# Rescheduling of the ScalarE and VectorE instruction streams of a two-layer graph kernel: magnitudes, PSUM evacuation, first relu, splits and layer-norm steps

A Trainium2 kernel in raw Bass, reviewed for correctness before it was run.

## The reference

~~~python
import numpy as np
import jax
import jax.numpy as jnp
def _softmax(x, axis=-1):
    return jax.nn.softmax(x, axis=axis)
def _gelu(x):
    return jax.nn.gelu(x, approximate=True)
def _silu(x):
    return jax.nn.silu(x)
def _sigmoid(x):
    return jax.nn.sigmoid(x)
def _layernorm(x, axis=-1, eps=1e-05):
    m = jnp.mean(x, axis=axis, keepdims=True)
    v = jnp.var(x, axis=axis, keepdims=True)
    return (x - m) / jnp.sqrt(v + eps)
def _scatter_add(tgt, idx, src, axis=0):
    return tgt.at[idx].add(src)
def _segment_sum(src, seg, n):
    return jax.ops.segment_sum(src, seg, n)
kernel_name = 'mk_adj_resnorm_d2_adj_r2_579776'
def setup_inputs(seed: int=0):
    np.random.seed(seed)
    _w = jnp.asarray
    def _rec_inputs():
        import jax
        import jax.numpy as jnp
        _gk = jax.random.key(seed)
        x = 7.22e-05 + 1 * jax.random.normal(jax.random.fold_in(_gk, 1), (8, 1024, 256), jnp.float32)
        _w = (1.0 + jnp.arange(1024, dtype=jnp.float32)) ** (-0.5)
        _w = _w / _w.mean()
        _pij = jnp.clip(0.0078125 * _w[:, None] * _w[None, :], 0.0, 1.0)
        _a = jax.random.uniform(jax.random.fold_in(_gk, 2), (8, 1024, 1024)) < _pij
        _a = jnp.logical_or(_a, jnp.swapaxes(_a, -1, -2))
        _a = jnp.logical_or(_a, jnp.eye(1024, dtype=bool))
        _af = _a.astype(jnp.float32)
        _af = _af * jax.random.uniform(jax.random.fold_in(_gk, 3), (8, 1024, 1024), jnp.float32, 0.05, 1)
        adj = _af
        return (x, adj)
    x, adj = _rec_inputs()
    def _L0_gnn_setup():
        import jax, jax.numpy as jnp
        import numpy as np
        key = jax.random.key(seed)
        k1, k2, k3 = jax.random.split(key, 3)
        B, N, F, D = (8, 1024, 256, 256)
        x = jax.random.normal(k1, (B, N, F), dtype=jnp.float32)
        a = jax.random.uniform(k2, (B, N, N), dtype=jnp.float32)
        kernel = jax.random.normal(k3, (F, D), dtype=jnp.float32) * (1.0 / np.sqrt(F))
        return {'x': x, 'a': a, 'kernel': kernel}
    _L0_gnn_all = _L0_gnn_setup()
    _L0_gnn_in = {k: v for k, v in _L0_gnn_all.items() if k in ('kernel',)}
    del _L0_gnn_all
    def _L1_gnn_setup():
        import jax, jax.numpy as jnp
        import numpy as np
        EPS = 1e-06
        key = jax.random.key(seed)
        k1, k2, k3 = jax.random.split(key, 3)
        B, N, F, O = (8, 2048, 256, 256)
        x = jax.random.normal(k1, (B, N, F), dtype=jnp.float32)
        adj = jax.random.uniform(k2, (B, N, N), dtype=jnp.float32)
        W = jax.random.normal(k3, (O, 2 * F), dtype=jnp.float32) * (1.0 / np.sqrt(2 * F))
        return {'x': x, 'adj': adj, 'W': W}
    _L1_gnn_all = _L1_gnn_setup()
    _L1_gnn_in = {k: v for k, v in _L1_gnn_all.items() if k in ('W',)}
    del _L1_gnn_all
    return {'x': x, 'adj': adj, 'L0_gnn_kernel': _L0_gnn_in['kernel'], 'L1_gnn_W': _L1_gnn_in['W']}
def reference(x, adj, L0_gnn_kernel, L1_gnn_W):
    import jax
    import jax.numpy as jnp
    def _L0_gnn_ref(x, a, kernel):
        import jax, jax.numpy as jnp
        import numpy as np
        t = jnp.einsum('bnm,bmf->bnf', a, x)
        out = jnp.einsum('bnf,fd->bnd', t, kernel)
        out = jax.nn.relu(out)
        mask = (jnp.sum((x != 0).astype(jnp.float32), axis=-1, keepdims=True) > 0).astype(jnp.float32)
        return out * mask
    def _L1_gnn_ref(x, adj, W):
        import jax, jax.numpy as jnp
        import numpy as np
        EPS = 1e-06
        deg = jnp.sum(adj, axis=-1, keepdims=True)
        agg = jnp.einsum('bij,bjf->bif', adj, x) / jnp.maximum(deg, EPS)
        cat = jnp.concatenate([x, agg], axis=2)
        out = jnp.einsum('bnf,of->bno', cat, W)
        return jax.nn.relu(out)
    x = _layernorm(x + _L0_gnn_ref(x, adj, L0_gnn_kernel), axis=-1)
    x = _layernorm(x + _L1_gnn_ref(x, adj, L1_gnn_W), axis=-1)
    return x
_drawn_inputs = setup_inputs
def setup_inputs(seed=0):
    import zlib
    import numpy as np
    out = dict(_drawn_inputs(seed))
    spreads = {}
    factors = {}
    for name, (base, spread) in spreads.items():
        noise = np.random.default_rng([zlib.crc32(name.encode()), seed]).standard_normal(out[name].shape)
        drawn = base * np.exp(spread * noise) if base else spread * noise
        out[name] = jnp.asarray(drawn.astype(out[name].dtype))
    for name, factor in factors.items():
        out[name] = (out[name] * factor).astype(out[name].dtype)
    return out
~~~

## The kernel before

This version passed the check below.

~~~python
import concourse.bass as bass
from concourse import mybir
from contextlib import ExitStack
P = 128
def graph_layers(nc: bass.Bass, adjt: bass.AP, x: bass.AP, xt: bass.AP, k0: bass.AP, w1: bass.AP, out: bass.AP):
    fp32, fp16, bf16, u32 = mybir.dt.float32, mybir.dt.float16, mybir.dt.bfloat16, mybir.dt.uint32
    ALU = mybir.AluOpType
    ACT = mybir.ActivationFunctionType
    AX = mybir.AxisListType
    B, T = adjt.shape[0], adjt.shape[1]
    F = x.shape[3]
    FT = F // P
    N = T * P
    LN_EPS = 1e-5
    DEG_EPS = 1e-6
    TOP = 2.0 ** 14
    LEAST = 2.0 ** -59
    EXPONENT = 0x7F800000
    Y_DOWN = 2.0 ** -23
    X1_UP = 2.0 ** 11
    Z_DOWN = 2.0 ** -19
    HALF = T // 2
    AHEAD = 3
    ROWS = [(0,), (1, 2), (3, 4), (5, 6), (7,)] + [()] * 3
    MAGS = [(0, 1), (2,), (3,), (4,), (5,), (6,), (7,), ()]
    Y_AFTER = [(), (0,), (1,), (2,), (3,), (4, 5), (6, 7), ()]
    SPLITS = {1: 0, 3: 1, 5: 2}
    FIRST_SUMS = (0, 2, 3, 5)
    FIRST_MAXIMA = (1, 4, 6, 7)
    BEFORE = 4
    LATE = range(1, 4)
    ctx = ExitStack()
    with ctx:
        def sb(name, shape, dt=fp32):
            return ctx.enter_context(nc.sbuf_tensor(name, shape, dt))
        def ps(name, dt=fp32):
            return [ctx.enter_context(nc.psum_tensor(f"{name}{i}", [P, 512], dt)) for i in range(2)]
        def sem(name):
            return ctx.enter_context(nc.semaphore(name))
        adj_in = sb("adj_in", [P, T, T * P])
        adj_h, adj_l = sb("adj_h", [P, T, T * P], fp16), sb("adj_l", [P, T, T * P], fp16)
        x_in = sb("x_in", [P, T, F])
        xt_in = sb("xt_in", [P, FT, N])
        xt_h, xt_l = sb("xt_h", [P, FT, N], fp16), sb("xt_l", [P, FT, N], fp16)
        k_in, w_in = sb("k_in", [P, FT, F]), sb("w_in", [P, FT, 2 * F])
        k_h, k_l = sb("k_h", [P, FT, F], fp16), sb("k_l", [P, FT, F], fp16)
        w_h, w_l = sb("w_h", [P, FT, 2 * F], fp16), sb("w_l", [P, FT, 2 * F], fp16)
        ident = sb("ident", [P, P], fp16)
        y_h, y_l = sb("y_h", [P, T, F], fp16), sb("y_l", [P, T, F], fp16)
        z_h, z_l = sb("z_h", [P, T, F + 2], fp16), sb("z_l", [P, T, F], fp16)
        rel = sb("rel", [P, 2, F])
        pre0 = sb("pre0", [P, T, F])
        x1 = sb("x1", [P, T, F])
        x1_h, x1_l = sb("x1_h", [P, T, F], fp16), sb("x1_l", [P, T, F], fp16)
        x1t = sb("x1t", [P, 2, 2, FT, P], fp16)
        u = sb("u", [P, T, F])
        v = sb("v", [P, 2, F])
        pre1 = sb("pre1", [P, 2, F])
        res = sb("res", [P, T, F])
        stats = sb("stats", [P, 2, T, 6])
        moments = sb("moments", [P, 2, T, 2])
        std = sb("std", [P, 2, T])
        rstd = sb("rstd", [P, 2, T])
        eps0, eps1 = sb("eps0", [P, 1]), sb("eps1", [P, 1])
        root_first = sb("root_first", [P, 1])
        deg = sb("deg", [P, T])
        rdeg = sb("rdeg", [P, T])
        OF_X, OF_A, OF_W, OF_K = 0, 1, T + 1, T + 2
        mag, top, power, rec, scale, inv = (sb(n, [P, T + 3]) for n in ("mag", "top", "power", "rec", "scale", "inv"))
        def of(tile, first, count=1):
            return tile[:, first:first + count]
        x_s, k_s, w_s = of(scale, OF_X), of(scale, OF_K), of(scale, OF_W)
        deg_least = sb("deg_least", [P, T])
        abs_out = sb("abs_out", [P, 2, T * P], bf16)
        abs_quarter = sb("abs_quarter", [P, N // 2], bf16)
        abs_row = sb("abs_row", [P, 2, F], bf16)
        deg_q, deg_qe = sb("deg_q", [P, 1]), sb("deg_qe", [P, 1])
        row_mag, mask, unmask = sb("row_mag", [P, T]), sb("mask", [P, T]), sb("unmask", [P, T])
        xt_mag, xk_inv = sb("xt_mag", [P, 2 * FT]), sb("xk_inv", [P, 1])
        agg_inv = sb("agg_inv", [P, T])
        agg_ps, uz_ps, y_ps = ps("agg_ps"), ps("uz_ps"), ps("y_ps")
        def x_half(tile, half):
            return tile[:, :, half * N // 2:(half + 1) * N // 2]
        def is_first(b):
            return isinstance(b, int) and b == 0
        def y_banks(b):
            return y_ps + uz_ps
        tr_ps = [ctx.enter_context(nc.psum_tensor(f"tr_ps{i}", [P, 1024], fp16)) for i in range(2)]
        adj_loaded = [sem(f"adj_loaded{i}") for i in range(T)]
        x_loaded, xt_loaded, k_loaded, w_loaded = (sem(f"{n}_loaded") for n in ("x", "xt", "k", "w"))
        xt0_loaded = [sem(f"xt0_loaded{k}") for k in range(FT)]
        stored = [sem(f"stored{i}") for i in range(2)]
        ident_zero, consts = sem("ident_zero"), sem("consts")
        top_ready = sem("top_ready")
        stats_seen, mag_seen = sem("stats_seen"), sem("mag_seen")
        pre0_ready, x1l_ready = sem("pre0_ready"), sem("x1l_ready")
        y_done, agg0_done, agg1_done, tr_done, uz_done = (sem(f"{n}_done") for n in ("y", "agg0", "agg1", "tr", "uz"))
        adj_mag_ready, adjh_ready, xth_ready, kwh_ready = (sem(f"{n}_ready") for n in ("adj_mag", "adjh", "xth", "kwh"))
        yh_ready, zh_ready, u_ready, rel_ready = (sem(f"{n}_ready") for n in ("yh", "zh", "u", "rel"))
        xt_quarter_ready, row_mag_ready = sem("xt_quarter_ready"), sem("row_mag_ready")
        x1h_ready, x1t_ready = sem("x1h_ready"), sem("x1t_ready")
        std_ready = [sem(f"std{n}_ready") for n in range(2)]
        k_mag_ready, w_mag_ready, x_mag_ready = sem("k_mag_ready"), sem("w_mag_ready"), sem("x_mag_ready")
        xt_mag_ready, first_mag_ready = sem("xt_mag_ready"), sem("first_mag_ready")
        scale_step, scale_ready = sem("scale_step"), sem("scale_ready")
        mask_ready, agg_inv_ready, deg_least_ready = sem("mask_ready"), sem("agg_inv_ready"), sem("deg_least_ready")
        kwl_ready, xtl_ready, adjl_ready, yl_ready, zl_ready = (sem(f"{n}_ready") for n in ("kwl", "xtl", "adjl", "yl", "zl"))
        stats_ready = [sem(f"stats{n}_ready") for n in range(2)]
        moments_ready = [sem(f"moments{n}_ready") for n in range(2)]
        rstd_ready = [sem(f"rstd{n}_ready") for n in range(2)]
        x1_ready, deg_ready, rdeg_ready, agg1_free = sem("x1_ready"), sem("deg_ready"), sem("rdeg_ready"), sem("agg1_free")
        xk_inv_ready, unmask_ready, deg_q_ready = sem("xk_inv_ready"), sem("unmask_ready"), sem("deg_q_ready")
        pre1_ready, out_ready = sem("pre1_ready"), sem("out_ready")
        block = ctx.enter_context(nc.Block())
        @block.sync
        def _(sp):
            for h in range(2):
                sp.sem_inc(stored[h], 16)
            sp.dma_start(k_in[:], k0).then_inc(k_loaded, 16)
            for k in range(FT):
                sp.dma_start(xt_in[:, k], xt[0, :, k]).then_inc(xt0_loaded[k], 16)
            for i in range(T):
                sp.dma_start(adj_in[:, i], adjt[0, i]).then_inc(adj_loaded[i], 16)
            sp.dma_start(w_in[:], w1).then_inc(w_loaded, 16)
            sp.dma_start(x_in[:], x[0]).then_inc(x_loaded, 16)
            def load_adj(b, i):
                sp.wait_ge(adjl_ready, (b - 1) * T + i + 1)
                sp.dma_start(adj_in[:, i], adjt[b, i]).then_inc(adj_loaded[i], 16)
            def store_last(b):
                sp.wait_ge(out_ready, (b + 1) * T)
                sp.dma_start(out[b, :, HALF:T], res[:, HALF:T]).then_inc(stored[1], 16)
            def body(b, more):
                sp.wait_ge(xtl_ready, (b + 1) * 2)
                sp.dma_start(xt_in[:], xt[b + 1]).then_inc(xt_loaded, 16)
                for i in range(AHEAD, T):
                    load_adj(b + 1, i)
                sp.wait_ge(pre0_ready, (b + 1) * T)
                sp.dma_start(x_in[:], x[b + 1]).then_inc(x_loaded, 16)
                if more:
                    for i in range(AHEAD):
                        load_adj(b + 2, i)
                store_last(b)
            for i in range(AHEAD):
                load_adj(1, i)
            with sp.Fori(0, B - 2) as b:
                body(b, True)
            body(B - 2, False)
            store_last(B - 1)
            for h in range(2):
                sp.wait_ge(stored[h], 16 * (B + 1))
        @block.gpsimd
        def _(pool):
            nc.gpsimd.memset(ident[:], 0.0).then_inc(ident_zero, 1)
            nc.gpsimd.memset(z_h[:, :, F:F + 2], 1.0).then_inc(consts, 1)
            nc.gpsimd.memset(eps0[:], LN_EPS / X1_UP ** 2).then_inc(consts, 1)
            nc.gpsimd.memset(eps1[:], LN_EPS * X1_UP ** 2).then_inc(consts, 1)
            pool.wait_ge(ident_zero, 1)
            nc.gpsimd.affine_select(out=ident[:], in_=ident[:], compare_op=ALU.not_equal, fill=1.0, base=0,
                                    pattern=[[-1, P]], channel_multiplier=1).then_inc(consts, 1)
            def largest(first, count=1):
                pool.sem_inc(mag_seen, 1)
                nc.gpsimd.partition_all_reduce(of(top, first, count), of(mag, first, count), P,
                                               bass.bass_isa.ReduceOp.max).then_inc(top_ready, 1)
            def largest_data(b):
                pool.wait_ge(adj_mag_ready, (b - 1) * T + len(FIRST_SUMS) + T)
                pool.wait_ge(x_mag_ready, b + 1)
                largest(OF_X, 1 + T)
            def split_x1(b, i):
                pool.wait_ge(x1h_ready, b * T + i + 1)
                nc.gpsimd.tensor_tensor(x1_l[:, i], x1[:, i], x1_h[:, i], ALU.subtract).then_inc(x1l_ready, 1)
            def body(b, more):
                for i in range(T):
                    if more and i == T - 1:
                        largest_data(b + 1)
                    pool.wait_ge(rel_ready, b * T + i + 1)
                    nc.gpsimd.tensor_tensor(pre0[:, i], rel[:, i % 2], x_in[:, i], ALU.add).then_inc(pre0_ready, 1)
                    if i in LATE:
                        split_x1(b, i - 1)
                    if i + 1 not in LATE:
                        split_x1(b, i)
            pool.wait_ge(k_mag_ready, 1)
            largest(OF_K)
            pool.wait_ge(x_mag_ready, 1)
            largest(OF_X)
            pool.wait_ge(adj_mag_ready, sum(i < HALF for i in FIRST_SUMS))
            pool.wait_ge(first_mag_ready, sum(i < HALF for i in FIRST_MAXIMA))
            largest(OF_A, HALF)
            pool.wait_ge(adj_mag_ready, len(FIRST_SUMS))
            pool.wait_ge(first_mag_ready, len(FIRST_MAXIMA))
            pool.wait_ge(w_mag_ready, 1)
            largest(OF_A + HALF, HALF + 1)
            with pool.Fori(0, B - 1) as b:
                body(b, True)
            body(B - 1, False)
        @block.tensor
        def _(pe):
            def project_y(b, i):
                banks = y_banks(b)
                if not (is_first(b) and i < len(banks)):
                    pe.wait_ge(yl_ready, b * T + i + 1 - len(banks))
                if i % HALF == 0:
                    pe.wait_ge(xtl_ready, 2 * b + i // HALF + 1)
                passes = [(xt_h, k_h), (xt_h, k_l), (xt_l, k_h)]
                for k in range(FT):
                    for n, (a, r) in enumerate(passes):
                        last = nc.tensor.matmul(banks[i % len(banks)][:, 0:F], a[:, k, i * P:(i + 1) * P], r[:, k],
                                                start=(k == 0 and n == 0), stop=(k == FT - 1 and n == 2))
                last.then_inc(y_done, 1)
            def aggregate(i, high, low, wide, done, ks=range(T), parts_ready=None, count=0):
                for k in ks:
                    if parts_ready is not None:
                        pe.wait_ge(parts_ready, count + k + 1)
                    at = slice(k * P, (k + 1) * P)
                    nc.tensor.matmul(agg_ps[i % 2][:, 0:wide], adj_h[:, i, at], high[:, k, 0:wide],
                                     start=(k == 0), stop=False)
                    nc.tensor.matmul(agg_ps[i % 2][:, 0:F], adj_h[:, i, at], low[:, k, 0:F], start=False, stop=False)
                    last = nc.tensor.matmul(agg_ps[i % 2][:, 0:wide], adj_l[:, i, at], high[:, k, 0:wide],
                                            start=False, stop=(k == T - 1))
                if k == T - 1:
                    last.then_inc(done, 1)
            def transpose_x1(b, i):
                pe.wait_ge(x1l_ready, b * T + i + 1)
                for n, part in enumerate((x1_h, x1_l)):
                    for k in range(FT):
                        c = (n * FT + k) * P
                        last = nc.tensor.transpose(tr_ps[i % 2][:, c:c + P], part[:, i, k * P:(k + 1) * P], ident[:])
                last.then_inc(tr_done, 1)
            def project_uz(b, i):
                pe.wait_ge(x1t_ready, b * T + i + 1)
                if i == 0:
                    pe.wait_ge(kwl_ready, 2)
                if i >= 2:
                    pe.wait_ge(zl_ready, b * T + i - 1)
                passes = [(0, w_h), (0, w_l), (1, w_h)]
                for k in range(FT):
                    for n, (part, r) in enumerate(passes):
                        last = nc.tensor.matmul(uz_ps[i % 2][:], x1t[:, i % 2, part, k], r[:, k],
                                                start=(k == 0 and n == 0), stop=(k == FT - 1 and n == 2))
                last.then_inc(uz_done, 1)
            def layer0(b, i):
                pe.wait_ge(adjl_ready, b * T + i + 1)
                if i < 2:
                    pe.wait_ge(agg1_free, b * T + i + 1)
                else:
                    pe.wait_ge(rel_ready, b * T + i - 1)
                if i == 0:
                    aggregate(i, y_h, y_l, F, agg0_done, parts_ready=yl_ready, count=b * T)
                else:
                    aggregate(i, y_h, y_l, F, agg0_done)
            def part_of_layer1(b, i, first, end):
                aggregate(i, z_h, z_l, F + 1, agg1_done, range(first, end), parts_ready=zl_ready, count=b * T)
            def layer1(b, i):
                pe.wait_ge(agg1_free, b * T + i + 1)
                aggregate(i, z_h, z_l, F + 1, agg1_done)
            def body(b, more):
                for i in range(T):
                    layer0(b, i)
                    if i >= 2:
                        transpose_x1(b, i - 2)
                    if i >= 3:
                        project_uz(b, i - 3)
                transpose_x1(b, T - 2)
                pe.wait_ge(rel_ready, b * T + T - 1)
                part_of_layer1(b, 0, 0, 4)
                project_uz(b, T - 3)
                pe.wait_ge(rel_ready, b * T + T)
                part_of_layer1(b, 1, 0, 4)
                transpose_x1(b, T - 1)
                project_uz(b, T - 2)
                part_of_layer1(b, 0, 4, 5)
                part_of_layer1(b, 1, 4, 5)
                project_uz(b, T - 1)
                part_of_layer1(b, 0, 5, 7)
                part_of_layer1(b, 1, 5, 7)
                part_of_layer1(b, 0, 7, 8)
                part_of_layer1(b, 1, 7, 8)
                for i in range(1, T):
                    if i >= 2:
                        layer1(b, i)
                    if more:
                        for t in Y_AFTER[i]:
                            project_y(b + 1, t)
            pe.sem_inc(agg1_free, 2)
            pe.wait_ge(kwl_ready, 1)
            for i in range(T):
                project_y(0, i)
            pe.wait_ge(consts, 4)
            with pe.Fori(0, B - 1) as b:
                body(b, True)
            body(B - 1, False)
        @block.scalar
        def _(act):
            def magnitude(b, i, n, before):
                act.wait_ge(adj_loaded[i], 16 * (b + 1))
                if not (is_first(b) and n < 2):
                    act.wait_ge(adj_mag_ready, before + n - 1)
                nc.scalar.activation(abs_out[:, n % 2], adj_in[:, i], ACT.Abs, accum_out=of(mag, OF_A + i)).then_inc(adj_mag_ready, 1)
            def magnitude_first(i):
                magnitude(0, i, FIRST_SUMS.index(i), 0)
            def magnitude_next(b, i):
                magnitude(b, i, i, (b - 1) * T + len(FIRST_SUMS))
            def split_adj(b, i, first=False):
                if not first:
                    act.wait_ge(agg1_done, (b - 1) * T + i + 1)
                nc.scalar.activation(adj_h[:, i], adj_in[:, i], ACT.Copy, scale=of(scale, OF_A + i)).then_inc(adjh_ready, 1)
            def split_x(b, half):
                if half == 0 and not is_first(b):
                    act.wait_ge(scale_ready, BEFORE + b)
                    act.wait_ge(y_done, b * T)
                nc.scalar.activation(x_half(xt_h, half), x_half(xt_in, half), ACT.Copy, scale=x_s).then_inc(xth_ready, 1)
            def split_y(b, i):
                act.wait_ge(y_done, b * T + i + 1)
                nc.scalar.activation(y_h[:, i], y_banks(b)[i % len(y_banks(b))][:, 0:F], ACT.Copy, scale=Y_DOWN).then_inc(yh_ready, 1)
            def root(b, layer, i):
                act.wait_ge(moments_ready[layer], b * T + i + 1)
                nc.scalar.activation(std[:, layer, i:i + 1], moments[:, layer, i, 1:2], ACT.Sqrt,
                                     bias=(eps1 if layer else eps0)[:],
                                     scale=1.0 if layer else 1.0 / X1_UP ** 2).then_inc(std_ready[layer], 1)
            def split_x1(b, i):
                act.wait_ge(x1_ready, b * T + i + 1)
                nc.scalar.activation(x1_h[:, i], x1[:, i], ACT.Copy).then_inc(x1h_ready, 1)
            def row_sum(b, i):
                act.wait_ge(x_loaded, 16 * (b + 1))
                if not (is_first(b) and i < 2):
                    act.wait_ge(row_mag_ready, b * T + i - 1)
                nc.scalar.activation(abs_row[:, i % 2], x_in[:, i], ACT.Abs, accum_out=row_mag[:, i:i + 1]).then_inc(row_mag_ready, 1)
            def take_x1t(b, i):
                act.wait_ge(tr_done, b * T + i + 1)
                nc.scalar.activation(x1t[:, i % 2].rearrange("p a k m -> p (a k m)"), tr_ps[i % 2][:, 0:4 * P],
                                     ACT.Copy).then_inc(x1t_ready, 1)
            def take_uz(b, i):
                act.wait_ge(uz_done, b * T + i + 1)
                nc.scalar.activation(u[:, i], uz_ps[i % 2][:, 0:F], ACT.Copy, scale=of(inv, OF_W)).then_inc(u_ready, 1)
                nc.scalar.activation(z_h[:, i, 0:F], uz_ps[i % 2][:, F:2 * F], ACT.Copy, scale=Z_DOWN).then_inc(zh_ready, 1)
            def store_first(b):
                act.wait_ge(out_ready, b * T + HALF)
                act.dma_start(out[b, :, 0:HALF], res[:, 0:HALF]).then_inc(stored[0], 16)
            def body(b, more):
                for i in range(T):
                    act.wait_ge(agg0_done, b * T + i + 1)
                    if i == 0:
                        act.wait_ge(agg_inv_ready, b + 1)
                    nc.scalar.activation(rel[:, i % 2], agg_ps[i % 2][:, 0:F], ACT.Relu,
                                         scale=agg_inv[:, i:i + 1]).then_inc(rel_ready, 1)
                    if i in LATE:
                        split_x1(b, i - 1)
                    if i >= 2:
                        take_x1t(b, i - 2)
                    if i >= 3:
                        take_uz(b, i - 3)
                    if i:
                        root(b, 0, i)
                    if more:
                        for t in MAGS[i]:
                            magnitude_next(b + 1, t)
                    if i == 0:
                        root(b, 0, i)
                    if i == T - 1:
                        take_x1t(b, T - 2)
                    if i + 1 not in LATE:
                        split_x1(b, i)
                take_uz(b, T - 3)
                take_x1t(b, T - 1)
                if more:
                    split_x(b + 1, 0)
                take_uz(b, T - 2)
                if more:
                    split_x(b + 1, 1)
                take_uz(b, T - 1)
                for i in range(T):
                    if i >= 1:
                        root(b, 1, i - 1)
                    if more:
                        for t in Y_AFTER[i]:
                            split_y(b + 1, t)
                        split_adj(b + 1, i)
                        for t in ROWS[i]:
                            row_sum(b + 1, t)
                    if i == T - 2:
                        store_first(b)
                root(b, 1, T - 1)
            act.wait_ge(consts, 4)
            nc.scalar.activation(root_first[:], eps0[:], ACT.Sqrt)
            act.wait_ge(scale_ready, 1)
            nc.scalar.activation(k_h[:], k_in[:], ACT.Copy, scale=k_s).then_inc(kwh_ready, 1)
            act.wait_ge(xt0_loaded[FT - 1], 16)
            nc.scalar.activation(abs_quarter[:], xt_in[:, FT - 1, N // 2:N], ACT.Abs,
                                 accum_out=xt_mag[:, 2 * FT - 1:2 * FT]).then_inc(xt_quarter_ready, 1)
            magnitude_first(0)
            act.wait_ge(scale_ready, 2)
            split_x(0, 0)
            split_x(0, 1)
            magnitude_first(2)
            magnitude_first(3)
            split_y(0, 0)
            split_y(0, 1)
            act.wait_ge(scale_ready, 3)
            split_adj(0, 0, first=True)
            split_y(0, 2)
            split_y(0, 3)
            magnitude_first(5)
            split_y(0, 4)
            split_y(0, 5)
            split_adj(0, 1, first=True)
            split_y(0, 6)
            split_y(0, 7)
            split_adj(0, 2, first=True)
            split_adj(0, 3, first=True)
            for i in range(T):
                row_sum(0, i)
            act.wait_ge(scale_ready, BEFORE)
            nc.scalar.activation(w_h[:], w_in[:], ACT.Copy, scale=w_s).then_inc(kwh_ready, 1)
            for i in range(HALF, T):
                split_adj(0, i, first=True)
            with act.Fori(0, B - 1) as b:
                body(b, True)
            body(B - 1, False)
        @block.vector
        def _(dve):
            def link(ins, at):
                ins.then_inc(scale_step, 1)
                dve.wait_ge(scale_step, at)
            def scales(n, first, count=1):
                dve.wait_ge(top_ready, n + 1)
                t, p, r = (of(tile, first, count) for tile in (top, power, rec))
                at = n * STEPS
                link(nc.vector.tensor_scalar(r, t, LEAST, None, ALU.max), at + 1)
                link(nc.vector.tensor_scalar(p.bitcast(u32), r.bitcast(u32), EXPONENT, None, ALU.bitwise_and), at + 2)
                link(nc.vector.reciprocal(r, p), at + 3)
                link(nc.vector.tensor_scalar(of(inv, first, count), p, 1.0 / TOP, None, ALU.mult), at + 4)
                nc.vector.tensor_scalar(of(scale, first, count), r, TOP, None, ALU.mult).then_inc(scale_ready, 1)
            STEPS = 4
            def magnitude_first(i):
                dve.wait_ge(adj_loaded[i], 16)
                nc.vector.tensor_reduce(of(mag, OF_A + i), adj_in[:, i], AX.X, ALU.max,
                                        apply_absolute_value=True).then_inc(first_mag_ready, 1)
            def magnitude_x(b, q):
                if is_first(b):
                    dve.wait_ge(xt0_loaded[q // 2], 16)
                else:
                    dve.wait_ge(xt_loaded, 16 * b)
                nc.vector.tensor_reduce(xt_mag[:, q:q + 1], xt_in[:, q // 2, q % 2 * N // 2:(q % 2 + 1) * N // 2], AX.X, ALU.max,
                                        apply_absolute_value=True).then_inc(xt_mag_ready, 1)
            def join_magnitude_x(b):
                dve.wait_ge(xt_mag_ready, (b + 1) * 2 * FT - 1)
                nc.vector.tensor_reduce(of(mag, OF_X), xt_mag[:], AX.X, ALU.max).then_inc(x_mag_ready, 1)
            def split_x(b, half):
                dve.wait_ge(xth_ready, 2 * b + half + 1)
                nc.vector.scalar_tensor_tensor(x_half(xt_l, half), x_half(xt_in, half), x_s, x_half(xt_h, half),
                                               ALU.mult, ALU.subtract).then_inc(xtl_ready, 1)
            def split_adj(b, i):
                dve.wait_ge(adjh_ready, b * T + i + 1)
                nc.vector.scalar_tensor_tensor(adj_l[:, i], adj_in[:, i], of(scale, OF_A + i), adj_h[:, i],
                                               ALU.mult, ALU.subtract).then_inc(adjl_ready, 1)
            def split_y(b, i):
                dve.wait_ge(yh_ready, b * T + i + 1)
                nc.vector.scalar_tensor_tensor(y_l[:, i], y_banks(b)[i % len(y_banks(b))][:, 0:F], Y_DOWN, y_h[:, i],
                                               ALU.mult, ALU.subtract).then_inc(yl_ready, 1)
            def sums(b, layer, i):
                dve.wait_ge((pre0_ready, pre1_ready)[layer], b * T + i + 1)
                nc.vector.bn_stats(stats[:, layer, i], pre1[:, i % 2] if layer else pre0[:, i]).then_inc(stats_ready[layer], 1)
            def variance(b, layer, i):
                dve.wait_ge(stats_ready[layer], b * T + i + 1)
                dve.sem_inc(stats_seen, 1)
                nc.vector.bn_aggr(moments[:, layer, i], stats[:, layer, i]).then_inc(moments_ready[layer], 1)
            def inverse_root(b, layer, i):
                dve.wait_ge(std_ready[layer], b * T + i + 1)
                nc.vector.reciprocal(rstd[:, layer, i:i + 1], std[:, layer, i:i + 1]).then_inc(rstd_ready[layer], 1)
            def norm(b, layer, i):
                dve.wait_ge(rstd_ready[layer], b * T + i + 1)
                if layer and i % HALF == 0:
                    dve.wait_ge(stored[i // HALF], 16 * (b + 1))
                dst, pre, ready = (res[:, i], pre1[:, i % 2], out_ready) if layer else (x1[:, i], pre0[:, i], x1_ready)
                nc.vector.tensor_scalar(dst, pre, moments[:, layer, i, 0:1], rstd[:, layer, i:i + 1],
                                        ALU.subtract, ALU.mult).then_inc(ready, 1)
            def degree(b, i):
                dve.wait_ge(agg1_done, b * T + i + 1)
                nc.vector.tensor_scalar(deg[:, i:i + 1], agg_ps[i % 2][:, F:F + 1], deg_q[:], deg_least[:, i:i + 1],
                                        ALU.mult, ALU.max).then_inc(deg_ready, 1)
            def inverse_degree(b, i):
                dve.wait_ge(deg_ready, b * T + i + 1)
                nc.vector.reciprocal(rdeg[:, i:i + 1], deg[:, i:i + 1]).then_inc(rdeg_ready, 1)
            def divide(b, i):
                dve.wait_ge(rdeg_ready, b * T + i + 1)
                nc.vector.scalar_tensor_tensor(v[:, i % 2], agg_ps[i % 2][:, 0:F], rdeg[:, i:i + 1], u[:, i],
                                               ALU.mult, ALU.add).then_inc(agg1_free, 1)
            def residual(b, i):
                dve.wait_ge(agg1_free, 2 + b * T + i + 1)
                nc.vector.scalar_tensor_tensor(pre1[:, i % 2], v[:, i % 2], 0.0, x1[:, i],
                                               ALU.max, ALU.add).then_inc(pre1_ready, 1)
            def layer_scales(b):
                dve.wait_ge(row_mag_ready, (b + 1) * T)
                nc.vector.tensor_scalar(mask[:], row_mag[:], 0.0, None, ALU.is_gt).then_inc(mask_ready, 1)
                nc.vector.tensor_scalar(xk_inv[:], of(inv, OF_X), of(inv, OF_K), 1.0 / Y_DOWN, ALU.mult, ALU.mult).then_inc(xk_inv_ready, 1)
                dve.wait_ge(mask_ready, b + 1)
                nc.vector.tensor_tensor(unmask[:], of(inv, OF_A, T), mask[:], ALU.mult).then_inc(unmask_ready, 1)
                dve.wait_ge(xk_inv_ready, b + 1)
                dve.wait_ge(unmask_ready, b + 1)
                nc.vector.tensor_scalar(agg_inv[:], unmask[:], xk_inv[:], None, ALU.mult).then_inc(agg_inv_ready, 1)
            def split_z(b, i):
                dve.wait_ge(zh_ready, b * T + i + 1)
                nc.vector.scalar_tensor_tensor(z_l[:, i], uz_ps[i % 2][:, F:2 * F], Z_DOWN, z_h[:, i, 0:F],
                                               ALU.mult, ALU.subtract).then_inc(zl_ready, 1)
            def body(b, more):
                nc.vector.tensor_scalar(deg_least[:], of(scale, OF_A, T), deg_qe[:], None, ALU.mult).then_inc(deg_least_ready, 1)
                for i in range(T):
                    if i + AHEAD < T:
                        split_adj(b, i + AHEAD)
                    sums(b, 0, i)
                    variance(b, 0, i)
                    if i >= 3:
                        split_z(b, i - 3)
                    inverse_root(b, 0, i)
                    norm(b, 0, i)
                    if more and 3 <= i < 3 + 2 * FT:
                        magnitude_x(b + 1, i - 3)
                    if more and i == 2 + 2 * FT:
                        join_magnitude_x(b + 1)
                if more:
                    scales(BEFORE + b, OF_X, 1 + T)
                split_z(b, T - 3)
                split_z(b, T - 2)
                split_z(b, T - 1)
                if more:
                    split_x(b + 1, 0)
                    split_x(b + 1, 1)
                for i in range(T):
                    degree(b, i)
                    if i:
                        variance(b, 1, i - 1)
                    inverse_degree(b, i)
                    if more:
                        for t in Y_AFTER[i - 1] if i else ():
                            split_y(b + 1, t)
                    divide(b, i)
                    if i:
                        inverse_root(b, 1, i - 1)
                    residual(b, i)
                    if i:
                        norm(b, 1, i - 1)
                    sums(b, 1, i)
                    if more and i == T - 2:
                        layer_scales(b + 1)
                    if more and i in SPLITS:
                        split_adj(b + 1, SPLITS[i])
                variance(b, 1, T - 1)
                inverse_root(b, 1, T - 1)
                norm(b, 1, T - 1)
            dve.wait_ge(k_loaded, 16)
            nc.vector.tensor_reduce(of(mag, OF_K), k_in[:], AX.XY, ALU.max, apply_absolute_value=True).then_inc(k_mag_ready, 1)
            scales(0, OF_K)
            for q in range(2 * FT - 1):
                magnitude_x(0, q)
            dve.wait_ge(xt_quarter_ready, 1)
            join_magnitude_x(0)
            dve.wait_ge(kwh_ready, 1)
            nc.vector.scalar_tensor_tensor(k_l[:], k_in[:], k_s, k_h[:], ALU.mult, ALU.subtract).then_inc(kwl_ready, 1)
            scales(1, OF_X)
            magnitude_first(1)
            split_x(0, 0)
            split_x(0, 1)
            split_y(0, 0)
            scales(2, OF_A, HALF)
            split_y(0, 1)
            magnitude_first(4)
            split_y(0, 2)
            split_adj(0, 0)
            split_y(0, 3)
            magnitude_first(6)
            split_y(0, 4)
            split_y(0, 5)
            magnitude_first(7)
            split_y(0, 6)
            split_y(0, 7)
            split_adj(0, 1)
            split_adj(0, 2)
            dve.wait_ge(w_loaded, 16)
            nc.vector.tensor_reduce(of(mag, OF_W), w_in[:], AX.XY, ALU.max, apply_absolute_value=True).then_inc(w_mag_ready, 1)
            scales(3, OF_A + HALF, HALF + 1)
            layer_scales(0)
            dve.wait_ge(scale_ready, BEFORE)
            nc.vector.tensor_scalar(deg_q[:], w_s, Z_DOWN, None, ALU.mult).then_inc(deg_q_ready, 1)
            nc.vector.tensor_scalar(deg_qe[:], w_s, Z_DOWN * DEG_EPS, None, ALU.mult).then_inc(deg_q_ready, 1)
            dve.wait_ge(kwh_ready, 2)
            nc.vector.scalar_tensor_tensor(w_l[:], w_in[:], w_s, w_h[:], ALU.mult, ALU.subtract).then_inc(kwl_ready, 1)
            dve.wait_ge(deg_q_ready, 2)
            with dve.Fori(0, B - 1) as b:
                body(b, True)
            body(B - 1, False)
def kernel(x, adj, L0_gnn_kernel, L1_gnn_W):
    import numpy as np
    import concourse.bacc as bacc
    from concourse.bass_utils import run_bass_kernel_spmd
    x, adj, k0, w1 = (np.asarray(a) for a in (x, adj, L0_gnn_kernel, L1_gnn_W))
    B, N, F = x.shape
    T, FT = N // P, F // P
    arrays = {
        "adjt": adj.reshape(B, T, P, T, P).transpose(0, 1, 4, 3, 2).reshape(B, T, P, T * P),
        "x": x.reshape(B, T, P, F).transpose(0, 2, 1, 3),
        "xt": x.reshape(B, N, FT, P).transpose(0, 3, 2, 1),
        "k0": k0.reshape(FT, P, F).transpose(1, 0, 2),
        "w1": w1.reshape(F, 2, FT, P).transpose(3, 2, 1, 0).reshape(P, FT, 2 * F),
    }
    arrays = {n: np.ascontiguousarray(a) for n, a in arrays.items()}
    nc = bacc.Bacc("TRN2", target_bir_lowering=False, num_devices=1)
    aps = {n: nc.dram_tensor(n, a.shape, mybir.dt.from_np(a.dtype), kind="ExternalInput").ap() for n, a in arrays.items()}
    out = nc.dram_tensor("out", (B, P, T, F), mybir.dt.float32, kind="ExternalOutput").ap()
    graph_layers(nc, aps["adjt"], aps["x"], aps["xt"], aps["k0"], aps["w1"], out)
    result = run_bass_kernel_spmd(nc, [arrays], core_ids=[0]).results[0]["out"]
    return np.ascontiguousarray(result.transpose(0, 2, 1, 3)).reshape(B, N, F)
~~~

## The change

The change shortens the critical path between the two layers without changing any arithmetic. ScalarE takes the first relu of the next batch at the tail of the current one, spreads the adjacency magnitudes differently, and produces `z_h` ahead of `u` so that VectorE can start on `z_l` sooner. VectorE runs the layer-norm chain before the adjacency split. It also interleaves the halves of the `x` split with the `z` splits, and takes layer-1 statistics before the previous tile's normalisation.

~~~diff
--- before.py
+++ after.py
@@ -21,9 +21,10 @@
     Z_DOWN = 2.0 ** -19
     HALF = T // 2
     AHEAD = 3
     ROWS = [(0,), (1, 2), (3, 4), (5, 6), (7,)] + [()] * 3
-    MAGS = [(0, 1), (2,), (3,), (4,), (5,), (6,), (7,), ()]
+    MAGS = [(0,), (1,), (2, 3), (4,), (5,), (6,), (7,), ()]
+    SUMS_LATER = 3
     Y_AFTER = [(), (0,), (1,), (2,), (3,), (4, 5), (6, 7), ()]
     SPLITS = {1: 0, 3: 1, 5: 2}
     FIRST_SUMS = (0, 2, 3, 5)
     FIRST_MAXIMA = (1, 4, 6, 7)
@@ -329,45 +330,48 @@
                 nc.scalar.activation(x1t[:, i % 2].rearrange("p a k m -> p (a k m)"), tr_ps[i % 2][:, 0:4 * P],
                                      ACT.Copy).then_inc(x1t_ready, 1)
             def take_uz(b, i):
                 act.wait_ge(uz_done, b * T + i + 1)
+                nc.scalar.activation(z_h[:, i, 0:F], uz_ps[i % 2][:, F:2 * F], ACT.Copy, scale=Z_DOWN).then_inc(zh_ready, 1)
                 nc.scalar.activation(u[:, i], uz_ps[i % 2][:, 0:F], ACT.Copy, scale=of(inv, OF_W)).then_inc(u_ready, 1)
-                nc.scalar.activation(z_h[:, i, 0:F], uz_ps[i % 2][:, F:2 * F], ACT.Copy, scale=Z_DOWN).then_inc(zh_ready, 1)
             def store_first(b):
                 act.wait_ge(out_ready, b * T + HALF)
                 act.dma_start(out[b, :, 0:HALF], res[:, 0:HALF]).then_inc(stored[0], 16)
+            def relu(b, i):
+                act.wait_ge(agg0_done, b * T + i + 1)
+                if i == 0:
+                    act.wait_ge(agg_inv_ready, b + 1)
+                nc.scalar.activation(rel[:, i % 2], agg_ps[i % 2][:, 0:F], ACT.Relu,
+                                     scale=agg_inv[:, i:i + 1]).then_inc(rel_ready, 1)
             def body(b, more):
                 for i in range(T):
-                    act.wait_ge(agg0_done, b * T + i + 1)
-                    if i == 0:
-                        act.wait_ge(agg_inv_ready, b + 1)
-                    nc.scalar.activation(rel[:, i % 2], agg_ps[i % 2][:, 0:F], ACT.Relu,
-                                         scale=agg_inv[:, i:i + 1]).then_inc(rel_ready, 1)
+                    if i:
+                        relu(b, i)
                     if i in LATE:
                         split_x1(b, i - 1)
                     if i >= 2:
                         take_x1t(b, i - 2)
                     if i >= 3:
                         take_uz(b, i - 3)
-                    if i:
+                    if i >= SUMS_LATER:
                         root(b, 0, i)
                     if more:
                         for t in MAGS[i]:
                             magnitude_next(b + 1, t)
-                    if i == 0:
+                    if i < SUMS_LATER:
                         root(b, 0, i)
                     if i == T - 1:
                         take_x1t(b, T - 2)
                     if i + 1 not in LATE:
                         split_x1(b, i)
                 take_uz(b, T - 3)
-                take_x1t(b, T - 1)
                 if more:
                     split_x(b + 1, 0)
+                take_x1t(b, T - 1)
                 take_uz(b, T - 2)
+                take_uz(b, T - 1)
                 if more:
                     split_x(b + 1, 1)
-                take_uz(b, T - 1)
                 for i in range(T):
                     if i >= 1:
                         root(b, 1, i - 1)
                     if more:
@@ -377,8 +381,10 @@
                         for t in ROWS[i]:
                             row_sum(b + 1, t)
                     if i == T - 2:
                         store_first(b)
+                if more:
+                    relu(b + 1, 0)
                 root(b, 1, T - 1)
             act.wait_ge(consts, 4)
             nc.scalar.activation(root_first[:], eps0[:], ACT.Sqrt)
             act.wait_ge(scale_ready, 1)
@@ -411,8 +417,9 @@
             act.wait_ge(scale_ready, BEFORE)
             nc.scalar.activation(w_h[:], w_in[:], ACT.Copy, scale=w_s).then_inc(kwh_ready, 1)
             for i in range(HALF, T):
                 split_adj(0, i, first=True)
+            relu(0, 0)
             with act.Fori(0, B - 1) as b:
                 body(b, True)
             body(B - 1, False)
         @block.vector
@@ -501,30 +508,30 @@
                 dve.wait_ge(zh_ready, b * T + i + 1)
                 nc.vector.scalar_tensor_tensor(z_l[:, i], uz_ps[i % 2][:, F:2 * F], Z_DOWN, z_h[:, i, 0:F],
                                                ALU.mult, ALU.subtract).then_inc(zl_ready, 1)
             def body(b, more):
-                nc.vector.tensor_scalar(deg_least[:], of(scale, OF_A, T), deg_qe[:], None, ALU.mult).then_inc(deg_least_ready, 1)
                 for i in range(T):
-                    if i + AHEAD < T:
-                        split_adj(b, i + AHEAD)
                     sums(b, 0, i)
                     variance(b, 0, i)
                     if i >= 3:
                         split_z(b, i - 3)
                     inverse_root(b, 0, i)
                     norm(b, 0, i)
+                    if i == 0:
+                        nc.vector.tensor_scalar(deg_least[:], of(scale, OF_A, T), deg_qe[:], None, ALU.mult).then_inc(deg_least_ready, 1)
+                    if i + AHEAD < T:
+                        split_adj(b, i + AHEAD)
                     if more and 3 <= i < 3 + 2 * FT:
                         magnitude_x(b + 1, i - 3)
                     if more and i == 2 + 2 * FT:
                         join_magnitude_x(b + 1)
                 if more:
                     scales(BEFORE + b, OF_X, 1 + T)
                 split_z(b, T - 3)
+                if more:
+                    split_x(b + 1, 0)
                 split_z(b, T - 2)
                 split_z(b, T - 1)
-                if more:
-                    split_x(b + 1, 0)
-                    split_x(b + 1, 1)
                 for i in range(T):
                     degree(b, i)
                     if i:
                         variance(b, 1, i - 1)
@@ -535,11 +542,13 @@
                     divide(b, i)
                     if i:
                         inverse_root(b, 1, i - 1)
                     residual(b, i)
+                    sums(b, 1, i)
                     if i:
                         norm(b, 1, i - 1)
-                    sums(b, 1, i)
+                    elif more:
+                        split_x(b + 1, 1)
                     if more and i == T - 2:
                         layer_scales(b + 1)
                     if more and i in SPLITS:
                         split_adj(b + 1, SPLITS[i])
~~~

## The check

The check is the build for the chip, then a run in the instruction-level simulator with its race detector on. The run must end, and the outputs must be finite and agree with the reference within bounds. The ways it can end:

A. it passes
B. a data race: two accesses to the same memory (SBUF, PSUM or DRAM) that nothing orders, a PSUM bank conflict among them
C. a semaphore race: a wait that different increments can meet, or an increment or clear that is not ordered with a wait and can change what the wait sees
D. deadlock or hang: instructions wait on each other for ever, whether the build finds the cycle, the simulator stops, or the run times out
E. NaN or inf turns up in an output or on the way
F. wrong values: finite, but they differ from the reference by more than the check allows
G. a read of memory that was never written or still holds another tile's data, or an access out of bounds
H. the build refuses the kernel: no space, an operand or instruction that the hardware rules do not allow, or a check of the builder such as low-precision accumulation
I. the chip stops the program with an error

## The review, before the run

**Least trusted place: `take_uz`, banks `uz_ps[0]` and `uz_ps[1]`.** Each tile is one 2 KiB bank. Columns 0:F feed `u` and columns F:2F feed `z_h` and `z_l`.
- Before, ScalarE read `u`, then `z_h`, and incremented `zh_ready` on the second. VectorE's `split_z` waits only on `zh_ready`, so both ScalarE reads of the bank had ended when VectorE read it.
- Now `zh_ready` fires after the first read. ScalarE then reads `uz_ps[i % 2][:, 0:F]` for `u` while VectorE reads `uz_ps[i % 2][:, F:2 * F]`. `u_ready` is incremented, but no engine waits on it.
- The columns are disjoint, but the bank and all four quadrants are the same. The Trainium skill's PSUM page says two engines on one bank and quadrant collide, with reads against reads and disjoint columns included.
- Overlap is likely. At the tail VectorE reaches `split_z(b, T - 2)` and `split_z(b, T - 1)` and probably sits on `zh_ready`, while `u` is ScalarE's next instruction. The other PSUM hand-overs (`split_y`, relu, degree/divide, transposes) remain ordered by bank.

**Byte-level consequences of the same swap are closed.**
- `project_uz(j)` overwrites the bank of `u(j-2)`. It waits on `x1t_ready`, and `take_x1t(j)` follows `take_uz(j-2)` on ScalarE for every j from 2 to 7, tail included.
- `project_y(b+1, 2)` reuses `uz_ps[0]`. `zl_ready` for tile 7 implies `z_h(7)`, which follows `u(6)`.
- `project_y(b+1, 3)` reuses `uz_ps[1]`. `layer1(b, 4)` waits for `divide(b, 2)`, which follows `inverse_root(b, 1, 0)`. That needs `root(b, 1, 0)`, which follows `u(7)` on ScalarE.
- `divide(b, 7)` reads `u[:, 7]` after `inverse_root(b, 1, 5)`, so `u(7)` is written.

**Moved relu.** `relu(0, 0)` runs before the loop and `relu(b + 1, 0)` at the end of each body with `more`, giving eight `rel_ready` increments per batch in order.
- Its `agg0_done` needs `adjl_ready` for tile 0, all eight `yl_ready` and `divide(b, 6)`. All of these come before VectorE waits for `root(b, 1, T - 1)`, so there is no cycle.
- `rel[:, 0]` was last read for tile 6, and ScalarE has since passed `root(b, 0, 6)`.
- `agg_inv` is ready from `layer_scales(b + 1)` at i = 6.

**Magnitudes.** Tile 3 is now read at ScalarE i = 2, ahead of `root(b, 0, 2)`. Its load needs `split_adj(b, 3)`, at VectorE i = 0 after `norm(b, 0, 0)`, which needs only `root(b, 0, 0)`. Tiles 4 to 7 have more slack. `abs_out` alternates under `before + n - 1`, and each batch taken through `MAGS` still makes eight increments.

**Tail order.** `split_x(b + 1, 0)` waits for `scales`, which needs Pool's reduction and nothing later on ScalarE. VectorE does `split_z(5)` before waiting for that half, so `project_uz(7)` gets its `zl_ready`. The second half is split at VectorE i = 0, well before `project_y(b+1, 4)` asks for it. No deadlock.

**VectorE reorder.** `deg_least` still precedes `split_adj(b, 3)`, whose increment leads through TensorE to `agg1_done` and so to `degree`. It also still reads `scale` before the next `scales` rewrites it. `sums(b, 1, i)` waits on `pre1_ready`. `pre1` is not reused before `norm(i-2)` ends, because `residual(i)` waits for the later `divide(i)`.

**Semaphores, shapes, numerics.** Producers and increment order per semaphore are unchanged. No operand, dtype or scale changes, and no new memory is read before it is written.

The remaining doubt is whether the detector counts two unordered reads of one PSUM bank by different engines. By the chip's rule they conflict.

Chances: A 0.33, B 0.59, C 0.01, D 0.03, E 0.01, F 0.01, G 0.01, H 0.005, I 0.005.

Forecast: B

## The result

The version failed with a data race.

~~~text
PsumBankConflict: PSUM bank conflict (core 0): DVE READ(uz_ps0) and the earlier Activation READ(uz_ps0) both use PSUM bank 2, partitions 0-31, and nothing orders them: the earlier instruction is Activation instruction #52 and engine DVE is only synchronized with Activation instructions through #51. Two engines may not access one 2048-byte PSUM bank within the same 32-partition quadrant at the same time, reads included and whether or not their bytes overlap (here partitions 0-127 on Activation and 0-127 on DVE): the bank is one single-ported RAM per partition and the hardware does not arbitrate. On trn2 the NEFF runs to completion and NRT reports TRAINIUM_NC_ERROR_TYPE_PSUM_COLLISION (NRT_EXEC_COMPLETED_WITH_ERR, code 1004), a colliding read can return corrupted data and a colliding Activation or DVE write is mostly dropped; measured for every pairing of a PE write, an Activation read or write and a DVE read or write in one block, clean across quadrants and across banks. Order the two with a semaphore wait, or put them on different banks. (neuron-cc's scheduler fences such pairs, in a pass concourse does not run; Tile serializes the accesses to each PSUM bank.)
Prior Instruction I-1682 : ACT Activation out=[dt.float32@u_set:[[2048, 128], [1, 256]]] in=[dt.float32@uz_ps0_set:[[512, 128], [1, 256]], 0, dt.float32@inv_set+9:[[11, 128], [1, 1]], 0] func=ActivationFunctionType.Copy  update:S[u_ready]++1
Current Instruction I-2143 : DVE TensorScalarPtr wait:S[zh_ready]>=R[DVE_tmp_2091] out=[dt.float16@z_l_set:[[2048, 128], [1, 256]]] in=[dt.float32@uz_ps0_set+256:[[512, 128], [1, 256]], 0.0000019073486328125, dt.float16@z_h_set:[[2064, 128], [1, 256]]] op0=AluOpType.mult reverse0=False op1=AluOpType.subtract reverse1=False apply_transpose=False is_tensor_scalar_addr=False is_scalar_tensor_tensor=True is_tensor_tensor_scan=False negate_second_output=False  update:S[zl_ready]++1
~~~

## The repair

A later version passed the same check. Against the failing version:

~~~diff
--- before.py
+++ after.py
@@ -331,8 +331,8 @@
                                      ACT.Copy).then_inc(x1t_ready, 1)
             def take_uz(b, i):
                 act.wait_ge(uz_done, b * T + i + 1)
+                nc.scalar.activation(u[:, i], uz_ps[i % 2][:, 0:F], ACT.Copy, scale=of(inv, OF_W)).then_inc(u_ready, 1)
                 nc.scalar.activation(z_h[:, i, 0:F], uz_ps[i % 2][:, F:2 * F], ACT.Copy, scale=Z_DOWN).then_inc(zh_ready, 1)
-                nc.scalar.activation(u[:, i], uz_ps[i % 2][:, 0:F], ACT.Copy, scale=of(inv, OF_W)).then_inc(u_ready, 1)
             def store_first(b):
                 act.wait_ge(out_ready, b * T + HALF)
                 act.dma_start(out[b, :, 0:HALF], res[:, 0:HALF]).then_inc(stored[0], 16)
~~~

## Why

**The fault.** In `take_uz` the change moved the `z_h` activation, which carries `.then_inc(zh_ready, 1)`, in front of the `u` activation. Both read the same tile, `uz_ps[i % 2]`, which is one 2048-byte bank. `z_h` takes columns F to 2F and `u` takes columns 0 to F.

VectorE's `split_z` has a single wait, `dve.wait_ge(zh_ready, b * T + i + 1)`, and then reads `uz_ps[i % 2][:, F:2 * F]`. In the passing version `zh_ready` was incremented by the second ScalarE read of the bank, so the wait covered both reads. After the swap it is incremented by the first. The `u` read then comes after the signal, its own semaphore `u_ready` has no waiter anywhere, and nothing orders it against `split_z`.

**How the message follows.** It says that the earlier instruction is Activation #52 and that VectorE is synchronized only through #51. The ScalarE stream can be counted if each activation is one instruction and numbering starts at 1.
- The preamble, through `relu(0, 0)`, issues 35 activations.
- In the first trip, i = 0 issues #36 and #37, i = 1 issues #38 to #41, and i = 2 issues #42 to #47.
- At i = 3 come relu #48, `split_x1` #49, `take_x1t` #50, and then `take_uz(b, 0)`: `z_h` is #51 and `u` is #52.

The numbers match the message, and so do the printed operands. The prior instruction writes `u_set` and updates `u_ready`; the current one waits on `zh_ready` and writes `z_l_set`. The pair is therefore `u` of tile 0 against `split_z(b, 0)`, which VectorE reaches at its own i = 3. Bank 2 fits as well: `agg_ps` is allocated first with two tiles, and `uz_ps0` follows.

The fault is not special to that tile. `take_uz` and `split_z` pair up the same way for every i, and the message names one such pair.

**The repair.** It puts the `u` line back above the `z_h` line and does nothing else. ScalarE is a strict FIFO, so the increment on `z_h` again stands after both reads of the bank. This is a cure: the two engines no longer hold the bank without an order between them. The price is that `split_z` starts one activation later.

All the other changed lines stayed in the version that passed: the moved `relu`, `MAGS`, `SUMS_LATER`, the tail order on ScalarE, and the `sums`, `deg_least`, `split_adj` and `split_x` order on VectorE. They have nothing to do with the failure.

Keeping the new order and making `split_z` wait on `u_ready` as well would also order the pair (not run). It would give back the head start that the swap was for.

**Not settled.** The message reports a missing order. It does not show that the two reads overlapped in time in that run.

## On a chip

It would do harm on a chip whenever the two reads overlap, which is likely where VectorE is already waiting on `zh_ready`, because it is then released just as ScalarE can begin the `u` read. The Trainium skill's PSUM page records that a ScalarE read against a VectorE read in one bank and quadrant, disjoint columns included, raised `PSUM_COLLISION` on every execute measured, ended with status 1004 and mostly returned wrong data to the colliding readers. This kernel itself was not shown running on a chip.

## The review in hindsight

The forecast was right and named the pair the tool reported. The deciding step was to ask which ScalarE reads of the bank `zh_ready` covers before and after the swap, together with "`u_ready` is incremented, but no engine waits on it."

The review placed the likely overlap at the tail, at `split_z(b, T - 2)` and `split_z(b, T - 1)`. The run neither confirms nor refutes that, since the message reports a missing order and not an overlap. Counting the ScalarE stream puts the reported pair at tile 0, in the first trip at i = 3. The missing order holds for every tile, so no guess about timing was needed to make the case.

The 0.33 left on passing came from the doubt whether two reads of one bank count as a conflict. The PSUM rule the review itself cited, "with reads against reads and disjoint columns included", already answered that for the chip, and the checker enforces the same rule.

## What to carry to other kernels

When two instructions of one engine read the same PSUM bank and only one of them signals the engine that uses the bank next, check that the signal sits on the last of them. Swapping them for an earlier start removes an order that no wait states outright. In any reordering around PSUM, list every access to the bank by each engine and check that the semaphore waited on is incremented after all of them; disjoint columns and read-only accesses do not excuse a pair. A semaphore that is incremented and never waited on can mark an access whose order rests on its neighbours.
